# A change to a kernel

A Trainium2 kernel in Tile for eight cores. Each change is traced through the code before it is run; then its result is given, and at the end why.

## The inputs

From the reference program:

~~~python
kernel_name = 'mk_adaln_ffn_d2_seqx_r8_6ee376'
~~~

The reference program's inputs, by name, type and shape, before any split over the cores:

~~~text
x: bfloat16 [32, 128, 128]
fside_BxS_0: bfloat16 [32, 128]
cond_1024: bfloat16 [32, 128]
L0_cond_coeffs: bfloat16 [3, 3, 3]
L0_ffn_Wg: bfloat16 [128, 8]
L0_ffn_bg: bfloat16 [8]
L0_ffn_W1: bfloat16 [8, 128, 256]
L0_ffn_b1: bfloat16 [8, 256]
L0_ffn_W2: bfloat16 [8, 256, 128]
L0_ffn_b2: bfloat16 [8, 128]
L1_cond_Wx: bfloat16 [128, 128]
L1_cond_Wh: bfloat16 [128, 128]
L1_cond_b: bfloat16 [128]
L1_ffn_ln_scale: bfloat16 [128]
L1_ffn_ln_bias: bfloat16 [128]
L1_ffn_gate_w: bfloat16 [8, 128]
L1_ffn_Wg: bfloat16 [8, 128, 256]
L1_ffn_Wu: bfloat16 [8, 128, 256]
L1_ffn_Wd: bfloat16 [8, 256, 128]
L1_ffn_sWg: bfloat16 [128, 256]
L1_ffn_sWu: bfloat16 [128, 256]
L1_ffn_sWd: bfloat16 [256, 128]
~~~

## The kernel

This version passes the check below. Parts that the changes do not touch are left out, as marked.

~~~python
import numpy as np
import ml_dtypes
from concourse import bass, mybir
F32 = mybir.dt.float32
BF = mybir.dt.bfloat16
FP16 = mybir.dt.float16
AF = mybir.ActivationFunctionType
OP = mybir.AluOpType
AX = mybir.AxisListType
E = 8
D = 128
NB = 32
W = 2 * NB
SWEEPS = 5
TOL = 2.0 ** -9
POOL_I = ((), (4, 6))
def input_shard_spec():
    b = ("core_a", "core_b", "hbm")
    return {
        "x": (b, None, None),
        "fside_BxS_0": (b, None),
        "cond_1024": (b, None),
    }
def _bc(ap, n):
    return ap.unsqueeze(len(ap.shape)).to_broadcast(list(ap.shape) + [n])
def _top2_gates(nc, pool, pre, lg, inv_t, eps, gt, w):
    v = nc.vector
    t3 = lambda n: pool.tile([128, 2, E], F32, name=pre + n)
    t2 = lambda n: pool.tile([128, 2], F32, name=pre + n)
    z, s2, rd = t2("z"), t2("s2"), t2("rd")
    mx, d, th, sel, den, ex, es = (t3(n) for n in "mx d th sel den ex es".split())
    for r in range(2):
        v.max(out=mx[:, r, :], in_=lg[:, r, :])
    yield
    w.tensor_tensor(d[:], lg, _bc(mx[:, :, 0], E), OP.subtract)
    v.tensor_tensor(sel[:], lg, _bc(mx[:, :, 1], E), OP.is_ge)
    yield
    nc.scalar.activation(th[:], d[:], AF.Tanh, scale=0.5 * inv_t)
    yield
    w.tensor_scalar(den[:], th[:], -1.0, 1.0, OP.mult, OP.add)
    yield
    v.reciprocal(den[:], den[:])
    w.tensor_scalar(ex[:], th[:], 1.0, None, OP.add)
    yield
    w.tensor_tensor(ex[:], ex[:], den[:], OP.mult)
    yield
    w.tensor_tensor(es[:], ex[:], sel[:], OP.mult)
    yield
    v.tensor_reduce(z[:], ex[:], AX.X, OP.add)
    v.tensor_reduce(s2[:], es[:], AX.X, OP.add)
    yield
    v.scalar_tensor_tensor(rd[:], z[:], float(eps), s2[:], OP.mult, OP.add)
    yield
    v.reciprocal(rd[:], rd[:])
    yield
    w.tensor_tensor(gt, es[:], _bc(rd[:], E), OP.mult)
    yield
def kernel(tc, ins, outs):
    nc = tc.nc
    out = outs[0]
    v, s, pe, g = nc.vector, nc.scalar, nc.tensor, nc.gpsimd
# ... lines 62 to 73 left out
    with tc.sbuf_pool(name="const", bufs=1) as cp, tc.sbuf_pool(name="work", bufs=1) as wp, \
            tc.sbuf_pool(name="rot", bufs=3) as rp, tc.psum_pool(name="ps", bufs=1) as pp:
        def bank(i, shape=(128, 512), dt=F32, name="bk"):
            return pp.tile(list(shape), dt, name=name, tag=f"k{i}", bufs=1)
        s.preload_act_table(AF.Gelu)
        f, c = ins["fside_BxS_0"], ins["cond_1024"]
        FC = [cp.tile([36, 128], BF, name=f"FC{i}") for i in range(2)]
        nc.sync.dma_start(out=FC[1][:], in_=c[:, :].unsqueeze(1).to_broadcast([4, 9, 128]))
        CT = cp.tile([128, 152], BF, name="CT")
        nc.scalar.dma_start(out=CT[:], in_=const_d[:])
        nc.sync.dma_start(out=FC[0][:], in_=f[:, :].unsqueeze(1).to_broadcast([4, 9, 128]))
        I = CT[:, 0:128]
        mk = CT[0:36, 128:152].bitcast(F32)
        cf = cp.tile([36, 3], BF, name="cf")
# ... lines 88 to 90 left out
        X = [cp.tile([128, 2, D], BF, name=f"X{h}") for h in range(2)]
        xv_ = [ins["x"][2 * h:2 * h + 2, :, :].flatten().rearrange("(p r d) -> p r d", p=128, r=2) for h in range(2)]
        Wx = cp.tile([128, 128], BF, name="Wx")
        Wh = cp.tile([128, 128], BF, name="Wh")
        nc.scalar.dma_start(out=X[0][:], in_=xv_[0])
        nc.scalar.dma_start(out=Wx[:], in_=ins["L1_cond_Wx"][:, :])
        dz = cp.tile([128, 512], BF, name="dz")
        v.memset(dz[:], 0.0)
        bpad = cp.tile([128, 128], BF, name="bpad")
        v.memset(bpad[:], 0.0)
        bgp = cp.tile([128, 2, E], BF, name="bgp")
# ... lines 102 to 104 left out
        W1 = cp.tile([128, E, 256], BF, name="W1")
        W2 = cp.tile([128, E, 2, D], BF, name="W2")
        w1v = ins["L0_ffn_W1"][:, :, :].rearrange("e d h -> d e h")
        w2v = ins["L0_ffn_W2"][:, :, :].rearrange("e (p c) d -> p e c d", c=2)
        b1r = cp.tile([8, 256], BF, name="b1r")
        b2r = cp.tile([8, D], BF, name="b2r")
# ... lines 111 to 117 left out
        Wg0 = cp.tile([128, E], BF, name="Wg0")
        nc.gpsimd.dma_start(out=Wg0[:], in_=ins["L0_ffn_Wg"][:, :])
        nc.gpsimd.dma_start(out=bgp[0:1, :, :], in_=ins["L0_ffn_bg"][:].unsqueeze(0).to_broadcast([2, E]).unsqueeze(0))
        hc4 = cp.tile([4, 128], BF, name="hc4")
        nc.gpsimd.dma_start(out=hc4[:], in_=c[:, :])
        gw = cp.tile([128, 8], BF, name="gw")
        ln = cp.tile([128, 2], BF, name="ln")
# ... lines 125 to 128 left out
        Wg = cp.tile([128, 9, 256], BF, name="Wg")
        Wu = cp.tile([128, 9, 256], BF, name="Wu")
        Wd = cp.tile([128, 9, 2, D], BF, name="Wd")
# ... lines 132 to 137 left out
        e0 = cp.tile([128, 128], BF, name="e0")
        v.memset(e0[:], 0.0)
        v.memset(e0[0:1, :], 1.0)
        ones16 = cp.tile([128, 256], BF, name="ones16")
        v.memset(ones16[:], 1.0)
        one1 = cp.tile([128, 1], FP16, name="one1")
        v.memset(one1[:], 1.0 / 128)
        epst = cp.tile([128, 1], F32, name="epst")
        v.memset(epst[:], 1e-5)
        Cm = cp.tile([128, 128], BF, name="Cm")
        g.tensor_scalar(Cm[:], I, 1.0 / 128, None, OP.subtract)
        mh = cp.tile([128, 2], F32, name="mh")
        g.memset(mh[:], -0.5)
        m128 = cp.tile([128, 128], F32, name="m128")
        g.memset(m128[:], 1.0 / 128)
        F36 = cp.tile([36, 3, 128], BF, name="F36")
        G36 = cp.tile([36, 2, 256], BF, name="G36")
        b1T = cp.tile([128, 2, 8], F32, name="b1T")
        h0T = cp.tile([128, 4], FP16, name="h0T")
# ... lines 157 to 159 left out
        for h, z in enumerate((a, b)):
            z.h = h
            z.xT = cp.tile([128, 256], BF, name=f"xT{h}")
            z.dW = cp.tile([128, 256], BF, name=f"dW{h}")
            z.gt0 = cp.tile([128, 2, E], F32, name=f"gtA{h}")
            z.gt1 = cp.tile([128, 2, E], F32, name=f"gtB{h}")
            z.yT = cp.tile([128, 256], BF, name=f"yT{h}")
            z.xp = cp.tile([128, 256], FP16, name=f"xp{h}")
            z.H = cp.tile([128, 256], FP16, name=f"H{h}")
            z.ends = [cp.tile([128, 2, NB + 1], FP16, name=f"end{h}{i}") for i in range(2)]
            z.mine = cp.tile([128, 2, D], BF, name=f"mine{h}")
            z.yp, z.u, z.hh, z.oe, z.pr = None, {}, {}, {}, {}
        y1 = [wp.tile([36, 128], BF, name=f"y1{i}") for i in range(2)]
        y2 = [wp.tile([36, 128], BF, name=f"y2{i}") for i in range(2)]
        def warm(n, k=0, cols=512):
            wz = bank(k, name="wz")
            for _ in range(n):
                pe.matmul(wz[:, 0:cols], dz[:, 0:128], dz[:, 0:cols], start=True, stop=True)
        def powers():
            s.activation(y1[0][:], FC[0][:], AF.Identity, scale=mk[:, 0:1], bias=mk[:, 1:2])
            s.activation(y2[0][:], FC[0][:], AF.Identity, scale=mk[:, 2:3], bias=mk[:, 3:4])
            v.tensor_scalar(y1[1][:], FC[1][:], mk[:, 4:5], mk[:, 5:6], OP.mult, OP.add)
            v.tensor_scalar(y2[1][:], FC[1][:], mk[:, 6:7], mk[:, 7:8], OP.mult, OP.add)
            gtab(0)
            gtab(1)
            for i in (2, 1, 0):
                v.scalar_tensor_tensor(F36[:, i, :], y1[0][:], cf[:, i:i + 1], y2[0][:], OP.mult, OP.mult)
        def gtab(n):
            gv = G36[:, n // 2].rearrange("p (c n q) -> p n c q", c=2, n=2)[:, n % 2]
            v.scalar_tensor_tensor(gv, y1[1][:].rearrange("p (q c) -> p c q", c=2), mk[:, 8 + n:9 + n],
                                   y2[1][:].rearrange("p (q c) -> p c q", c=2), OP.mult, OP.mult)
        def transp(z):
            wps = bank((1, 4)[z.h], (128, 256), BF, name="wps")
            for r in range(2):
                pe.transpose(wps[:, r * 128:(r + 1) * 128], X[z.h][:, r, :], I)
            s.copy(z.xT[:], wps[:])
        def cond(z):
# ... lines 197 to 202 left out
            ta = wp.tile([128, 256], F32, name=f"ta{h}")
# ... lines 204 to 211 left out
        def router0(z):
# ... lines 213 to 216 left out
            for r in range(2):
                pe.matmul(lp[:, r, :], z.dW[:, r * 128:(r + 1) * 128], Wg0[:], start=False, stop=r == 1,
                          skip_group_check=True)
            lg = wp.tile([128, 2, E], F32, name=f"lg{h}")
            v.tensor_copy(lg[:], lp[:])
            yield
            yield from _top2_gates(nc, wp, f"a{h}", lg[:], 1.0 / 5.0, 1e-9, z.gt0[:], (v, g)[z.h])
            z.gb = wp.tile([128, 2, E], BF, name=f"gb0{h}")
            (v, g)[z.h].tensor_copy(z.gb[:], z.gt0[:])
            yield
        def gates_t(z):
            gTp = bank((6, 7)[z.h], (8, 256), name="gTp")
            for r in range(2):
                pe.matmul(gTp[:, r * 128:(r + 1) * 128], z.gb[:, r, :], I, start=True, stop=True)
            z.gT = wp.tile([8, 256], BF, name=f"gT{z.h}")
            v.tensor_copy(z.gT[:], gTp[:])
        def up0(z, e):
            z.u[e] = bank(e % 2, (128, 2, 256), name="u")
            z.hh[e] = rp.tile([128, 2, 256], BF, name="h0", tag="h0", bufs=5)
            for cc in range(2):
                pe.matmul(z.u[e][:, cc, :], W1[:, e, cc::2], z.dW[:], start=True, stop=True)
        def gelu0(z, e, cc):
            s.activation(z.hh[e][:, cc, :], z.u[e][:, cc, :], AF.Gelu, bias=b1T[:, cc, e:e + 1])
        def down0(z, e):
            if e >= 6:
                z.oe[e] = bank(((3, 4), (2, 3))[z.h][e - 6], (128, 2, D), name="oe")
                dst = z.oe[e]
            else:
                if e % 2 == 0:
                    z.oe[e] = bank(((3, 4, 2), (2, 3, 4))[z.h][e // 2], (128, 2, 2, D), name="oe")
                dst = z.oe[e - e % 2][:, e % 2]
            hh = z.hh.pop(e)
            for r in range(2):
                for cc in range(2):
                    pe.matmul(dst[:, r, :], hh[:, cc, r * 128:(r + 1) * 128], W2[:, e, cc, :],
                              start=cc == 0, stop=cc == 1)
        def prod0(z, e):
            n = 1 if e >= 6 else 2
            z.pr[e] = rp.tile([128, n, 2, D], BF, name="pr", tag="pr")
            gv_ = z.gt0[:, :, e:e + n].rearrange("p r e -> p e r")
            src = z.oe.pop(e)[:]
            v.tensor_tensor(z.pr[e][:], src.unsqueeze(1) if n == 1 else src, _bc(gv_, D), OP.mult)
        def accum0(z, e):
            if z.yp is None:
                z.yp = bank(7, (128, 256), name="yp")
            pr = z.pr.pop(e)
            for k in range(1 if e >= 6 else 2):
                for r in range(2):
                    pe.matmul(z.yp[:, r * 128:(r + 1) * 128], pr[:, k, r, :], I, start=e + k + r == 0, stop=False,
                              skip_group_check=True)
        def experts0(z):
            up0(z, 0)
            yield
            for e in range(E):
                gelu0(z, e, 0)
                if e + 1 < E:
                    up0(z, e + 1)
                else:
                    up0(b, 0)
                if e == 6:
# ... lines 277 to 283 left out
                gelu0(z, e, 1)
                z.u.pop(e)
                if 0 < e < 7:
                    down0(z, e - 1)
# ... lines 288 to 293 left out
        def tail0(z):
            accum0(z, 4)
            yield
            pe.matmul(z.yp[:], b2r[:], z.gT[:], start=False, stop=False, skip_group_check=True)
            accum0(z, 6)
            yield
# ... lines 300 to 304 left out
            for ch in range(2):
                pe.matmul(z.ps[:, 2 * ch:2 * ch + 2], Wx[:], yv[:, ch], start=False, stop=False, skip_group_check=True)
                yield
            xp = bank(6 if z.h == 0 else 1, (128, 256), name="xp")
            pe.matmul(xp[:], Wx[:], z.xT[:], start=True, stop=False)
            pe.matmul(xp[:], bpad[:], ones16[:], start=False, stop=False)
            pe.matmul(xp[:], Wx[:], z.yT[:], start=False, stop=True)
            v.tensor_scalar(z.xp[:], xp[:], 60000.0, -60000.0, OP.min, OP.max)
            yield
        def classes(ap):
            return ap.rearrange("p (c n q ch) -> p ch c n q", c=2, n=2, ch=2)
        def sweep_bank(z, stop, k):
            ps = bank(k, (128, 8, 2, NB), name="step")
            xv = classes(z.xT[:])
            for ch in range(2):
                pe.matmul(ps[:, 2 * ch:2 * ch + 2], Wx[:], xv[:, ch], start=ch == 0, stop=False, skip_group_check=True)
            pe.matmul(ps[:, 0:4], bpad[:], ones16[:], start=False, stop=stop, skip_group_check=True)
            return ps
        def cls(ap, k):
            return ap.rearrange("p (c n q ch) -> p c ch n q", c=2, n=2, ch=2)[:, k % 2, k // 2]
        def steps(z, ps, prev, last, end, mid=None):
            for k in range(4):
                if prev is not None:
                    pe.matmul(ps[:, k], Wh[:], prev, start=False, stop=True, skip_group_check=True)
                if last:
                    dst = cls(z.H[:], k)
                elif k == 3:
                    dst = end[:, :, 1:1 + NB]
                else:
                    st = rp.tile([128, 2, NB], FP16, name="st", tag=f"st{z.h}")
                    dst = st[:]
                if k == 3 and mid:
                    mid()
                s.activation(dst, ps[:, k], AF.Tanh)
                prev = dst
                yield
        def guess(z):
            yield from steps(z, sweep_bank(z, True, 2 + z.h), None, False, z.ends[1])
        def fill(z, ps):
            xv = classes(z.xp[:])
            for ch in range(2):
                pe.matmul(ps[:, 2 * ch:2 * ch + 2], I, xv[:, ch], start=ch == 0, stop=False, skip_group_check=True)
        def rnn(z):
            for w in range(SWEEPS):
                h0, h1 = (slice(4 * q, 4 * q + 4) for q in (w % 2, 1 - w % 2))
                yield from steps(z, z.ps[:, h0], z.ends[(w + 1) % 2][:, :, 0:NB], w == SWEEPS - 1, z.ends[w % 2],
                                 (lambda: fill(z, z.ps[:, h1])) if w < SWEEPS - 1 else None)
        def verify(zs):
            d = wp.tile([128, 2, 2, NB - 1], F32, name="vd")
            cn = wp.tile([128, 2], F32, name="vc")
            for z in zs:
                v.tensor_tensor(d[:, z.h], cls(z.H[:], 3)[:, :, 0:NB - 1], z.ends[SWEEPS % 2][:, :, 1:NB], OP.subtract)
                v.tensor_reduce(cn[:, z.h:z.h + 1], d[:, z.h].rearrange("p n q -> p (n q)"), AX.X, OP.max,
                                apply_absolute_value=True)
                v.tensor_scalar(cn[:, z.h:z.h + 1], cn[:, z.h:z.h + 1], TOL, None, OP.is_le)
                yield
            vp = b.rl[0:1, 300:301]
            for z in zs:
                pe.matmul(vp, cn[:, z.h:z.h + 1], m128[:, 0:1], start=False, stop=z.h == 1, skip_group_check=True)
            bad = wp.tile([1, 1], mybir.dt.int32, name="bad")
            v.tensor_scalar(bad[:], vp, 2.0, None, OP.is_lt)
            a.flag = nc.values_load(bad[:], skip_runtime_bounds_check_because="only compared with 0")
            yield
        def redo(zs, k):
            wg, wu = (t[:].rearrange("p e (j c) -> p c e j", c=2) for t in (Wg, Wu))
            flat = lambda ap: ap.rearrange("p a j -> p (a j)")
            with tc.If(a.flag != 0):
                for z in zs:
                    st = z.ends[SWEEPS % 2]
                    with tc.For_i(0, NB, 1):
                        ps = bank(k, (128, 8, 2, NB), name="step")
                        fill(z, ps)
                        prev = st[:, :, 0:NB]
                        for q in range(4):
                            pe.matmul(ps[:, q], Wh[:], prev, start=False, stop=True, skip_group_check=True)
                            prev = cls(z.H[:], q)
                            s.activation(prev, ps[:, q], AF.Tanh)
                        v.tensor_copy(st[:, :, 1:1 + NB], prev)
                    fgt = wp.tile([128, 2, 9], F32, name=f"fw{z.h}")
                    drain(router1(z, k, v, fgt[:, :, 0:E], "f"))
                    v.memset(fgt[:, :, E:E + 1], 1.0 - z.h)
                    sa = wp.tile([128, 2, D], F32, name=f"fa{z.h}")
                    yb = bank(k, (128, 2, D), name="fy")
                    for r in range(2):
                        pe.matmul(yb[:, r, :], z.yT[:, r * 128:(r + 1) * 128], I, start=True, stop=True)
                    v.tensor_copy(sa[:], yb[:])
                    fg = wp.tile([128, 2, 256], BF, name=f"fg{z.h}")
                    ft = wp.tile([128, 2, 256], BF, name=f"ft{z.h}")
                    with tc.For_i(0, 9, 1) as e:
                        gp = bank(k, (128, 2, 256), name="fgp")
                        for cc in range(2):
                            pe.matmul(gp[:, cc, :], flat(wg[:, cc, bass.ds(e, 1), :]), z.H[:], start=True, stop=True)
                        s.activation(fg[:], gp[:], AF.Silu)
                        up = bank(k, (128, 2, 256), name="fup")
                        for cc in range(2):
                            pe.matmul(up[:, cc, :], flat(wu[:, cc, bass.ds(e, 1), :]), z.H[:], start=True, stop=True)
                        v.tensor_tensor(ft[:], fg[:], up[:], OP.mult)
                        po = bank(k, (128, 2, D), name="fo")
                        for r in range(2):
                            for cc in range(2):
                                pe.matmul(po[:, r, :], ft[:, cc, r * 128:(r + 1) * 128],
                                          flat(Wd[:, bass.ds(e, 1), cc, :]), start=cc == 0, stop=cc == 1)
                        for r in range(2):
                            v.scalar_tensor_tensor(sa[:, r, :], po[:, r, :], fgt[:, r, bass.ds(e, 1)], sa[:, r, :],
                                                   OP.mult, OP.add)
                    if z.h == 0:
                        v.tensor_tensor(z.mine[:], sa[:], X[0][:], OP.add)
                        continue
                    hi, lo = fix[:, 0], fix[:, 1]
                    sv = sa[:].rearrange("p r d -> p (r d)")
                    v.tensor_copy(hi, sv)
                    v.tensor_tensor(lo, sv, hi, OP.subtract)
                    v.memset(z.yT[:], 0.0)
                    v.memset(Wd[:, 0:E], 0.0)
        def consts1():
            gs = cp.tile([128, 8], F32, name="gs")
            g.tensor_tensor(gs[:], gw[:], ln[:, 0:1].to_broadcast([128, 8]), OP.mult)
            gp = cp.tile([128, 2, 8], BF, name="gsp")
            g.tensor_copy(gp[:, 0], gs[:])
            g.tensor_tensor(gp[:, 1], gs[:], gp[:, 0], OP.subtract)
            lnb = cp.tile([128, 128], BF, name="lnb")
# ... lines 426 to 429 left out
            pe.matmul(cps[:, 0], Cm[:], gp[:, 1], start=False, stop=True, skip_group_check=True)
            pe.matmul(cps[:, 1], lnb[:], gw[:], start=False, stop=True, skip_group_check=True)
            yield
            v.tensor_copy(Rt[:, 0:8], cps[:, 0])
            v.tensor_tensor(Rt[:, 8:16], cps[:, 0], Rt[:, 0:8], OP.subtract)
            v.tensor_copy(cb[:], cps[:, 1])
            yield
        fix = cp.tile([128, 2, 256], BF, name="fix")
        g.memset(fix[:], 0.0)
        Rt = cp.tile([128, 16], BF, name="Rt")
        cb = cp.tile([128, 8], F32, name="cb")
        def router1(z, k, w, gt, pre=""):
            h = f"{pre}{z.h}"
            bk = z.rl = bank(k, name="rl")
            hc, rl = bk[:, 0:256], bk[:, 256:274].rearrange("p (r x) -> p r x", r=2)
            pe.matmul(hc, Cm[:], z.H[:], start=True, stop=True, skip_group_check=True)
            yield
            sq = wp.tile([128, 256], FP16, name=f"sq{h}")
            s.activation(sq[:], hc, AF.Square)
            yield
            for r in range(2):
                cs = slice(r * 128, (r + 1) * 128)
                pe.matmul(rl[:, r, 0:8], z.H[:, cs], Rt[:, 0:8], start=False, stop=False, skip_group_check=True)
                pe.matmul(rl[:, r, 0:8], z.H[:, cs], Rt[:, 8:16], start=False, stop=True, skip_group_check=True)
            for r in range(2):
                pe.matmul(rl[:, r, 8:9], sq[:, r * 128:(r + 1) * 128], one1[:], start=False, stop=True,
                          skip_group_check=True)
            yield
            var = wp.tile([128, 2], F32, name=f"var{h}")
            s.activation(var[:], rl[:, :, 8], AF.Identity, bias=epst[:])
            yield
            g.tensor_tensor(var[:], var[:], mh[:], OP.pow)
            yield
            lg = wp.tile([128, 2, E], F32, name=f"lgb{h}")
            for r in range(2):
                v.scalar_tensor_tensor(lg[:, r, :], rl[:, r, 0:8], var[:, r:r + 1], cb[:], OP.mult, OP.add)
            yield
            yield from _top2_gates(nc, wp, f"b{h}", lg[:], 1.0, 1e-5, gt, w)
        class L1:
            def __init__(self, z):
                self.z, h = z, z.h
                self.order = ([8] + list(range(8)), list(range(8)) + [8])[h]
                self.gb, self.ub = ((0, 2), (2, 0))[h], ((1, 3), (3, 1))[h]
                self.gp, self.up, self.sg, self.t, self.oe = {}, {}, {}, {}, {}
                z.pend, z.acc = {}, None
            def G(self, i):
                p = self.gp[i] = bank(self.gb[i % 2], (128, 2, 256), name="gp")
                for cc in range(2):
                    pe.matmul(p[:, cc, :], Wg[:, self.order[i], cc::2], self.z.H[:], start=True, stop=True)
            def U(self, i):
                p = self.up[i] = bank(self.ub[i % 2], (128, 2, 256), name="up")
                for cc in range(2):
                    pe.matmul(p[:, cc, :], Wu[:, self.order[i], cc::2], self.z.H[:], start=True, stop=True)
            def S(self, i):
                self.sg[i] = rp.tile([128, 2, 256], BF, name="sg", tag="sg")
                s.activation(self.sg[i][:], self.gp.pop(i)[:], AF.Silu)
            def T(self, i):
                t = self.t[i] = rp.tile([128, 2, 256], BF, name="t1", tag="t1", bufs=4)
                if i in POOL_I[self.z.h]:
                    us = rp.tile([128, 2, 256], BF, name="us", tag="us")
                    s.copy(us[:], self.up.pop(i)[:])
                    g.tensor_tensor(t[:], self.sg.pop(i)[:], us[:], OP.mult)
                else:
                    v.tensor_tensor(t[:], self.sg.pop(i)[:], self.up.pop(i)[:], OP.mult)
            def acc(self):
                z = self.z
                z.acc = bank(7, (128, 2, D), name="acc")
                for r in range(2):
                    pe.matmul(z.acc[:, r, :], z.yT[:, r * 128:(r + 1) * 128], I, start=r == 0, stop=False,
                              skip_group_check=True)
                for q in range(2 * z.h):
                    pe.matmul(z.acc[:].rearrange("p r d -> p (r d)"), I, fix[:, q], start=False, stop=False,
                              skip_group_check=True)
            def D(self, i):
                e, t = self.order[i], self.t.pop(i)
                if e < 8 and e % 2 == 0:
                    self.oe[e // 2] = bank(4 + e // 2 % 2, (128, 2, 2, D), name="oe1")
                for r in range(2):
                    for cc in range(2):
                        dst = self.z.acc[:, r, :] if e == 8 else self.oe[e // 2][:, e % 2, r, :]
                        pe.matmul(dst, t[:, cc, r * 128:(r + 1) * 128], Wd[:, e, cc, :], start=e < 8 and cc == 0,
                                  stop=e < 8 and cc == 1, skip_group_check=e == 8)
            def P(self, k):
                p = self.z.pend[k] = rp.tile([128, 2, 2, D], BF, name="pr1", tag="pr")
                gv_ = self.z.gt1[:, :, 2 * k:2 * k + 2].rearrange("p r e -> p e r")
                v.tensor_tensor(p[:], self.oe.pop(k)[:], _bc(gv_, D), OP.mult)
            def A(self, k):
                p = self.z.pend.pop(k)
                for q in range(2):
                    pe.matmul(self.z.acc[:].rearrange("p r d -> p (r d)"), I, p[:, q].rearrange("p r d -> p (r d)"),
                              start=False, stop=k == 3 and q == 1, skip_group_check=True)
            def fin(self):
                v.tensor_tensor(self.z.mine[:], self.z.acc[:], X[self.z.h][:], OP.add)
        def ship(z):
            h = z.h
            every = cp.tile([128, 8, 256], BF, name=f"every{h}")
            with tc.collective(replica_groups=[list(range(8))], shared_outs=[every[:]], sems=1) as cc_:
                (recv,) = cc_.sems
                cc_.remote_dma_broadcast_einops(every[:], z.mine[:].rearrange("p r d -> p (r d)"), remote_sem=recv,
                                                repeat="R p f -> S p R f")
                cc_.wait_inc(recv, 16, acquire=[every[:]])
            ov = out[:, :, :].rearrange("(R h n) t d -> h R (n t d)", R=8, h=2)[h].rearrange("R (p f) -> p R f", p=128)
            nc.sync.dma_start(out=ov, in_=every[:])
        def step(gen, n=1):
            ok = True
            for _ in range(n):
                ok = next(gen, 0) is None
            return ok
        def drain(*gens):
            gens = list(gens)
            while gens:
                gens = [q for q in gens if step(q)]
        ET = mybir.EngineType
        with tc.manual_schedule(engines={ET.PE, ET.Activation, ET.DVE}):
            warm(8)
            powers()
            transp(a)
            ca, cb_, ga, gb = cond(a), cond(b), guess(a), guess(b)
            step(ca)
            step(ga)
# ... lines 550 to 553 left out
            step(ga)
            step(gb)
            step(ca)
            b1p = bank(1, (128, 2, 8), name="b1p")
# ... lines 558 to 612 left out
            def gl(e):
                gelu0(b, e, 0)
                gelu0(b, e, 1)
                b.u.pop(e)
# ... lines 617 to 636 left out
            work = {
                (4, 0): (lambda: down0(b, 2), lambda: drain(rtb), lambda: step(cs, 2)),
                (4, 1): (lambda: up0(b, 5),),
                (5, 0): (lambda: down0(b, 3), lambda: prod0(b, 0)),
                (5, 1): (lambda: up0(b, 6), lambda: gates_t(b)),
                (6, 0): (lambda: down0(b, 4), lambda: prod0(b, 2)),
                (6, 1): (lambda: up0(b, 7), lambda: accum0(b, 0)),
                (7, 0): (lambda: down0(b, 5), lambda: prod0(b, 4)),
                (7, 1): (lambda: down0(b, 6), lambda: prod0(b, 6)),
            }
            for e, cc in work:
                gelu0(b, e, cc)
                step(ra)
                for w in work[e, cc]:
                    w()
            s.preload_act_table(AF.Silu)
# ... lines 653 to 655 left out
            step(ra)
            b.ps = sweep_bank(b, False, 6)
            step(tb, 3)
            step(ra)
            step(tb)
            step(rb)
            step(ra)
            step(tb)
            step(rb)
            step(ra)
            step(tb)
            while step(ra):
                step(rb)
                warm(1, 4, 256)
            vf, ra_, rb_ = verify((a, b)), router1(a, 7, g, a.gt1[:]), router1(b, 6, g, b.gt1[:])
            la, lb = L1(a), L1(b)
            step(ra_)
            la.G(0)
            step(ra_)
            step(rb)
            la.U(0)
            step(ra_, 2)
            la.S(0)
            step(rb)
            la.G(1)
            step(ra_)
            for n in range(18):
                i, odd = divmod(n, 2)
                if n:
                    step(rb)
                if odd:
                    la.T(i)
                    if i < 8:
                        la.U(i + 1)
                elif n:
                    la.S(i)
                    if i < 8:
                        la.G(i + 1)
                    la.D(i - 1)
                else:
                    la.acc()
                if n in (9, 13, 17):
                    la.P(n // 4 - 2)
                if n in (12, 16):
                    la.A(n // 4 - 3)
                if 0 < n:
                    step(ra_, 2)
            drain(rb)
            step(rb_)
            la.D(8)
            la.P(3)
            lb.G(0)
            lb.U(0)
            la.A(2)
            step(vf, 2)
            step(rb_)
            step(vf)
            step(rb_)
            la.A(3)
            la.fin()
            redo((a, b), 0)
            ship(a)
            lb.acc()
            for i in range(9):
                lb.S(i)
                if i < 8:
                    lb.G(i + 1)
                if i:
                    lb.D(i - 1)
                step(rb_, 3)
                lb.T(i)
                if i < 8:
                    lb.U(i + 1)
                if i == 3:
                    drain(rb_)
                    lb.P(0)
                if i in (4, 6, 8):
                    lb.P(i // 2 - 1)
                if i in (4, 6, 8):
                    lb.A(i // 2 - 2)
            lb.D(8)
            lb.A(3)
            lb.fin()
            ship(b)
~~~

## The check

Each version is built for the chip and then run in the instruction-level simulator with its race detector on. The run must end, and the outputs must be finite and agree with the reference within bounds. A version can fail by a data race, a semaphore race, a deadlock, NaN or inf, wrong values, a read of memory that it has not written, or a refusal by the build. The simulator fills memory that was never written with NaN and refuses most reads of bytes that still belong to an earlier tile. Tile gives a tile its slot at its first write; tiles of one tag take their slots in the order in which the code first writes them, while other ready work may be reordered; a deadlock over slots is found when the kernel is built.

## Change 1, to the kernel above

~~~diff
--- before.py
+++ after.py
@@ -13,7 +13,7 @@
 W = 2 * NB
 SWEEPS = 5
 TOL = 2.0 ** -9
-POOL_I = ((), (4, 6))
+POOL_I = ((4, 6), (3, 5, 7))
 def input_shard_spec():
     b = ("core_a", "core_b", "hbm")
     return {
@@ -23,7 +23,7 @@
     }
 def _bc(ap, n):
     return ap.unsqueeze(len(ap.shape)).to_broadcast(list(ap.shape) + [n])
-def _top2_gates(nc, pool, pre, lg, inv_t, eps, gt, w):
+def _top2_gates(nc, pool, pre, lg, inv_t, eps, gt, w, fine=False):
     v = nc.vector
     t3 = lambda n: pool.tile([128, 2, E], F32, name=pre + n)
     t2 = lambda n: pool.tile([128, 2], F32, name=pre + n)
@@ -33,6 +33,8 @@
         v.max(out=mx[:, r, :], in_=lg[:, r, :])
     yield
     w.tensor_tensor(d[:], lg, _bc(mx[:, :, 0], E), OP.subtract)
+    if fine:
+        yield
     v.tensor_tensor(sel[:], lg, _bc(mx[:, :, 1], E), OP.is_ge)
     yield
     nc.scalar.activation(th[:], d[:], AF.Tanh, scale=0.5 * inv_t)
@@ -40,6 +42,8 @@
     w.tensor_scalar(den[:], th[:], -1.0, 1.0, OP.mult, OP.add)
     yield
     v.reciprocal(den[:], den[:])
+    if fine:
+        yield
     w.tensor_scalar(ex[:], th[:], 1.0, None, OP.add)
     yield
     w.tensor_tensor(ex[:], ex[:], den[:], OP.mult)
@@ -55,6 +59,58 @@
     yield
     w.tensor_tensor(gt, es[:], _bc(rd[:], E), OP.mult)
     yield
+class Plan:
+    ENGINES = ("PE", "ACT", "DVE", "Pool")
+    LAT = 180
+    OWN = {"PE": 0, "ACT": 60, "DVE": 120, "Pool": 100}
+    HOLD = {"PE": 100, "ACT": 200, "DVE": 0, "Pool": 0}
+    def __init__(self):
+        self.tasks = {}
+    def add(self, name, engine, dur, deps, prio, fn, *args):
+        self.tasks[name] = (engine, dur, [d for d in deps if d and d != name], prio, fn, args)
+    def run(self, done):
+        ts = self.tasks
+        known = lambda d: d in ts
+        deps = {n: [d for d in t[2] if known(d)] for n, t in ts.items()}
+        end, free, left = {}, dict.fromkeys(self.ENGINES, 0), dict(ts)
+        def lat(d, n):
+            return self.OWN.get(ts[d][0], 0) if ts[d][0] == ts[n][0] else self.LAT
+        def est(n, memo):
+            if n not in memo:
+                en = ts[n][0]
+                t = max(free.values()) if en == "ALL" else free[en]
+                if en == "ALL":
+                    t = 0
+                for d in deps[n]:
+                    e = end[d] if d in end else est(d, memo) + ts[d][1]
+                    t = max(t, e + lat(d, n))
+                memo[n] = t
+            return memo[n]
+        while left:
+            memo = {}
+            ready = [n for n in left if all(d in end for d in deps[n])]
+            urgent = [n for n in left if ts[n][3] == 0 and ts[n][0] in self.ENGINES]
+            ok = []
+            for n in ready:
+                en, dur, _, prio = ts[n][:4]
+                t = est(n, memo)
+                if prio and en in self.HOLD and any(
+                        ts[u][0] == en and t + dur > est(u, memo) + self.HOLD[en] and est(u, memo) >= t - 1 and
+                        est(u, memo) < t + dur for u in urgent):
+                    continue
+                ok.append((t, prio, n))
+            ok = ok or [(est(n, memo), ts[n][3], n) for n in ready]
+            t0 = min(ok)[0]
+            en = ts[min(ok)[2]][0]
+            t, prio, n = min((o for o in ok if ts[o[2]][0] == en and o[0] <= t0 + 40), key=lambda o: (o[1], o[0]))
+            fn, args = left.pop(n)[4:]
+            end[n] = t + ts[n][1]
+            if en == "ALL":
+                for q in free:
+                    free[q] = max(free[q], t) + ts[n][1]
+            else:
+                free[en] = end[n]
+            fn(*args)
 def kernel(tc, ins, outs):
     nc = tc.nc
     out = outs[0]
@@ -252,7 +308,7 @@
                               start=cc == 0, stop=cc == 1)
         def prod0(z, e):
             n = 1 if e >= 6 else 2
-            z.pr[e] = rp.tile([128, n, 2, D], BF, name="pr", tag="pr")
+            z.pr[e] = rp.tile([128, n, 2, D], BF, name="pr", tag="pr", bufs=6)
             gv_ = z.gt0[:, :, e:e + n].rearrange("p r e -> p e r")
             src = z.oe.pop(e)[:]
             v.tensor_tensor(z.pr[e][:], src.unsqueeze(1) if n == 1 else src, _bc(gv_, D), OP.mult)
@@ -322,48 +378,63 @@
             return ps
         def cls(ap, k):
             return ap.rearrange("p (c n q ch) -> p c ch n q", c=2, n=2, ch=2)[:, k % 2, k // 2]
-        def steps(z, ps, prev, last, end, mid=None):
+        def guess(z):
+            ps = sweep_bank(z, True, 2 + z.h)
+            prev = None
             for k in range(4):
-                if prev is not None:
+                if k:
                     pe.matmul(ps[:, k], Wh[:], prev, start=False, stop=True, skip_group_check=True)
-                if last:
-                    dst = cls(z.H[:], k)
-                elif k == 3:
-                    dst = end[:, :, 1:1 + NB]
-                else:
-                    st = rp.tile([128, 2, NB], FP16, name="st", tag=f"st{z.h}")
-                    dst = st[:]
-                if k == 3 and mid:
-                    mid()
-                s.activation(dst, ps[:, k], AF.Tanh)
-                prev = dst
+                prev = z.ends[1][:, :, 1:1 + NB]
+                if k < 3:
+                    prev = rp.tile([128, 2, NB], FP16, name="st", tag=f"st{z.h}")[:]
+                s.activation(prev, ps[:, k], AF.Tanh)
                 yield
-        def guess(z):
-            yield from steps(z, sweep_bank(z, True, 2 + z.h), None, False, z.ends[1])
         def fill(z, ps):
             xv = classes(z.xp[:])
             for ch in range(2):
                 pe.matmul(ps[:, 2 * ch:2 * ch + 2], I, xv[:, ch], start=ch == 0, stop=False, skip_group_check=True)
+        def rmm(z, n):
+            w, k = divmod(n, 4)
+            prev = z.prev if k else z.ends[(w + 1) % 2][:, :, 0:NB]
+            pe.matmul(z.ps[:, 4 * (w % 2) + k], Wh[:], prev, start=False, stop=True, skip_group_check=True)
+        def rfill(z, w):
+            fill(z, z.ps[:, 4 - 4 * (w % 2):8 - 4 * (w % 2)])
+        def rtanh(z, n):
+            w, k = divmod(n, 4)
+            if w == SWEEPS - 1:
+                z.prev = cls(z.H[:], k)
+            elif k == 3:
+                z.prev = z.ends[w % 2][:, :, 1:1 + NB]
+            else:
+                z.prev = rp.tile([128, 2, NB], FP16, name="st", tag=f"st{z.h}")[:]
+            s.activation(z.prev, z.ps[:, 4 * (w % 2) + k], AF.Tanh)
         def rnn(z):
-            for w in range(SWEEPS):
-                h0, h1 = (slice(4 * q, 4 * q + 4) for q in (w % 2, 1 - w % 2))
-                yield from steps(z, z.ps[:, h0], z.ends[(w + 1) % 2][:, :, 0:NB], w == SWEEPS - 1, z.ends[w % 2],
-                                 (lambda: fill(z, z.ps[:, h1])) if w < SWEEPS - 1 else None)
-        def verify(zs):
-            d = wp.tile([128, 2, 2, NB - 1], F32, name="vd")
-            cn = wp.tile([128, 2], F32, name="vc")
-            for z in zs:
-                v.tensor_tensor(d[:, z.h], cls(z.H[:], 3)[:, :, 0:NB - 1], z.ends[SWEEPS % 2][:, :, 1:NB], OP.subtract)
-                v.tensor_reduce(cn[:, z.h:z.h + 1], d[:, z.h].rearrange("p n q -> p (n q)"), AX.X, OP.max,
-                                apply_absolute_value=True)
-                v.tensor_scalar(cn[:, z.h:z.h + 1], cn[:, z.h:z.h + 1], TOL, None, OP.is_le)
+            for n in range(4 * SWEEPS):
+                z.n = n + 1
+                rmm(z, n)
+                if n % 4 == 3 and n // 4 < SWEEPS - 1:
+                    rfill(z, n // 4)
+                rtanh(z, n)
                 yield
+        def verify(z):
+            d = wp.tile([128, 2, NB - 1], F32, name=f"vd{z.h}")
+            v.tensor_tensor(d[:], cls(z.H[:], 3)[:, :, 0:NB - 1], z.ends[SWEEPS % 2][:, :, 1:NB], OP.subtract)
+            yield
+            z.cn = wp.tile([128, 1], F32, name=f"vc{z.h}")
+            v.tensor_reduce(z.cn[:], d[:].rearrange("p n q -> p (n q)"), AX.X, OP.max, apply_absolute_value=True)
+            yield
+            v.tensor_scalar(z.cn[:], z.cn[:], TOL, None, OP.is_le)
+            yield
+        def verdict(zs):
             vp = b.rl[0:1, 300:301]
             for z in zs:
-                pe.matmul(vp, cn[:, z.h:z.h + 1], m128[:, 0:1], start=False, stop=z.h == 1, skip_group_check=True)
+                pe.matmul(vp, z.cn[:], m128[:, 0:1], start=False, stop=z.h == 1, skip_group_check=True)
+            yield
             bad = wp.tile([1, 1], mybir.dt.int32, name="bad")
             v.tensor_scalar(bad[:], vp, 2.0, None, OP.is_lt)
+            yield
             a.flag = nc.values_load(bad[:], skip_runtime_bounds_check_because="only compared with 0")
+            redo(zs, 0)
             yield
         def redo(zs, k):
             wg, wu = (t[:].rearrange("p e (j c) -> p c e j", c=2) for t in (Wg, Wu))
@@ -464,33 +535,32 @@
             for r in range(2):
                 v.scalar_tensor_tensor(lg[:, r, :], rl[:, r, 0:8], var[:, r:r + 1], cb[:], OP.mult, OP.add)
             yield
-            yield from _top2_gates(nc, wp, f"b{h}", lg[:], 1.0, 1e-5, gt, w)
+            yield from _top2_gates(nc, wp, f"b{h}", lg[:], 1.0, 1e-5, gt, w, pre == "")
         class L1:
             def __init__(self, z):
                 self.z, h = z, z.h
                 self.order = ([8] + list(range(8)), list(range(8)) + [8])[h]
                 self.gb, self.ub = ((0, 2), (2, 0))[h], ((1, 3), (3, 1))[h]
-                self.gp, self.up, self.sg, self.t, self.oe = {}, {}, {}, {}, {}
+                self.gp, self.up, self.us, self.sg, self.t, self.oe = {}, {}, {}, {}, {}, {}
                 z.pend, z.acc = {}, None
-            def G(self, i):
-                p = self.gp[i] = bank(self.gb[i % 2], (128, 2, 256), name="gp")
-                for cc in range(2):
-                    pe.matmul(p[:, cc, :], Wg[:, self.order[i], cc::2], self.z.H[:], start=True, stop=True)
-            def U(self, i):
-                p = self.up[i] = bank(self.ub[i % 2], (128, 2, 256), name="up")
-                for cc in range(2):
-                    pe.matmul(p[:, cc, :], Wu[:, self.order[i], cc::2], self.z.H[:], start=True, stop=True)
+            def G(self, i, cc):
+                if not cc:
+                    self.gp[i] = bank(self.gb[i % 2], (128, 2, 256), name="gp")
+                pe.matmul(self.gp[i][:, cc, :], Wg[:, self.order[i], cc::2], self.z.H[:], start=True, stop=True)
+            def U(self, i, cc):
+                if not cc:
+                    self.up[i] = bank(self.ub[i % 2], (128, 2, 256), name="up")
+                pe.matmul(self.up[i][:, cc, :], Wu[:, self.order[i], cc::2], self.z.H[:], start=True, stop=True)
             def S(self, i):
-                self.sg[i] = rp.tile([128, 2, 256], BF, name="sg", tag="sg")
+                self.sg[i] = rp.tile([128, 2, 256], BF, name="sg", tag="sg", bufs=8)
                 s.activation(self.sg[i][:], self.gp.pop(i)[:], AF.Silu)
+            def C(self, i):
+                self.us[i] = rp.tile([128, 2, 256], BF, name="us", tag="us", bufs=4)
+                s.copy(self.us[i][:], self.up.pop(i)[:])
             def T(self, i):
-                t = self.t[i] = rp.tile([128, 2, 256], BF, name="t1", tag="t1", bufs=4)
-                if i in POOL_I[self.z.h]:
-                    us = rp.tile([128, 2, 256], BF, name="us", tag="us")
-                    s.copy(us[:], self.up.pop(i)[:])
-                    g.tensor_tensor(t[:], self.sg.pop(i)[:], us[:], OP.mult)
-                else:
-                    v.tensor_tensor(t[:], self.sg.pop(i)[:], self.up.pop(i)[:], OP.mult)
+                t = self.t[i] = rp.tile([128, 2, 256], BF, name="t1", tag="t1", bufs=8)
+                e, up = (g, self.us) if i in POOL_I[self.z.h] else (v, self.up)
+                e.tensor_tensor(t[:], self.sg.pop(i)[:], up.pop(i)[:], OP.mult)
             def acc(self):
                 z = self.z
                 z.acc = bank(7, (128, 2, D), name="acc")
@@ -500,24 +570,22 @@
                 for q in range(2 * z.h):
                     pe.matmul(z.acc[:].rearrange("p r d -> p (r d)"), I, fix[:, q], start=False, stop=False,
                               skip_group_check=True)
-            def D(self, i):
-                e, t = self.order[i], self.t.pop(i)
-                if e < 8 and e % 2 == 0:
+            def D(self, i, r):
+                e, t = self.order[i], self.t[i]
+                if e < 8 and e % 2 == 0 and r == 0:
                     self.oe[e // 2] = bank(4 + e // 2 % 2, (128, 2, 2, D), name="oe1")
-                for r in range(2):
-                    for cc in range(2):
-                        dst = self.z.acc[:, r, :] if e == 8 else self.oe[e // 2][:, e % 2, r, :]
-                        pe.matmul(dst, t[:, cc, r * 128:(r + 1) * 128], Wd[:, e, cc, :], start=e < 8 and cc == 0,
-                                  stop=e < 8 and cc == 1, skip_group_check=e == 8)
+                for cc in range(2):
+                    dst = self.z.acc[:, r, :] if e == 8 else self.oe[e // 2][:, e % 2, r, :]
+                    pe.matmul(dst, t[:, cc, r * 128:(r + 1) * 128], Wd[:, e, cc, :], start=e < 8 and cc == 0,
+                              stop=e < 8 and cc == 1, skip_group_check=e == 8)
             def P(self, k):
-                p = self.z.pend[k] = rp.tile([128, 2, 2, D], BF, name="pr1", tag="pr")
+                p = self.z.pend[k] = rp.tile([128, 2, 2, D], BF, name="pr1", tag="pr", bufs=6)
                 gv_ = self.z.gt1[:, :, 2 * k:2 * k + 2].rearrange("p r e -> p e r")
                 v.tensor_tensor(p[:], self.oe.pop(k)[:], _bc(gv_, D), OP.mult)
-            def A(self, k):
-                p = self.z.pend.pop(k)
-                for q in range(2):
-                    pe.matmul(self.z.acc[:].rearrange("p r d -> p (r d)"), I, p[:, q].rearrange("p r d -> p (r d)"),
-                              start=False, stop=k == 3 and q == 1, skip_group_check=True)
+            def A(self, k, q):
+                p = self.z.pend[k]
+                pe.matmul(self.z.acc[:].rearrange("p r d -> p (r d)"), I, p[:, q].rearrange("p r d -> p (r d)"),
+                          start=False, stop=k == 3 and q == 1, skip_group_check=True)
             def fin(self):
                 v.tensor_tensor(self.z.mine[:], self.z.acc[:], X[self.z.h][:], OP.add)
         def ship(z):
@@ -667,73 +735,65 @@
             while step(ra):
                 step(rb)
                 warm(1, 4, 256)
-            vf, ra_, rb_ = verify((a, b)), router1(a, 7, g, a.gt1[:]), router1(b, 6, g, b.gt1[:])
-            la, lb = L1(a), L1(b)
-            step(ra_)
-            la.G(0)
-            step(ra_)
-            step(rb)
-            la.U(0)
-            step(ra_, 2)
-            la.S(0)
-            step(rb)
-            la.G(1)
-            step(ra_)
-            for n in range(18):
-                i, odd = divmod(n, 2)
-                if n:
-                    step(rb)
-                if odd:
-                    la.T(i)
-                    if i < 8:
-                        la.U(i + 1)
-                elif n:
-                    la.S(i)
-                    if i < 8:
-                        la.G(i + 1)
-                    la.D(i - 1)
-                else:
-                    la.acc()
-                if n in (9, 13, 17):
-                    la.P(n // 4 - 2)
-                if n in (12, 16):
-                    la.A(n // 4 - 3)
-                if 0 < n:
-                    step(ra_, 2)
-            drain(rb)
-            step(rb_)
-            la.D(8)
-            la.P(3)
-            lb.G(0)
-            lb.U(0)
-            la.A(2)
-            step(vf, 2)
-            step(rb_)
-            step(vf)
-            step(rb_)
-            la.A(3)
-            la.fin()
-            redo((a, b), 0)
-            ship(a)
-            lb.acc()
-            for i in range(9):
-                lb.S(i)
-                if i < 8:
-                    lb.G(i + 1)
-                if i:
-                    lb.D(i - 1)
-                step(rb_, 3)
-                lb.T(i)
-                if i < 8:
-                    lb.U(i + 1)
-                if i == 3:
-                    drain(rb_)
-                    lb.P(0)
-                if i in (4, 6, 8):
-                    lb.P(i // 2 - 1)
-                if i in (4, 6, 8):
-                    lb.A(i // 2 - 2)
-            lb.D(8)
-            lb.A(3)
-            lb.fin()
+            plan = Plan()
+            add = plan.add
+            last = 4 * SWEEPS - 1
+            for n in range(b.n, last + 1):
+                w, k = divmod(n, 4)
+                add(f"rm{n}", "PE", 33, [f"rt{n - 1}", f"rf{w - 1}"], 0, rmm, b, n)
+                if k == 3 and w < SWEEPS - 1:
+                    add(f"rf{w}", "PE", 132, [f"rm{n}"], 1, rfill, b, w)
+                add(f"rt{n}", "ACT", 104, [f"rm{n}"], 0, rtanh, b, n)
+            for z, nm in ((a, "a"), (b, "b")):
+                gen = router1(z, (5, 6)[z.h], g, z.gt1[:])
+                chain = [("PE", 131), ("ACT", 264), ("PE", 30), ("ACT", 146), ("Pool", 664), ("DVE", 276), ("DVE", 154),
+                         ("Pool", 167), ("DVE", 85), ("ACT", 107), ("Pool", 163), ("DVE", 169), ("Pool", 212),
+                         ("Pool", 176), ("Pool", 176), ("DVE", 170), ("DVE", 71), ("DVE", 81), ("Pool", 169)]
+                prev = f"rt{last}" if z.h else ""
+                for q, (en, dur) in enumerate(chain):
+                    add(f"q{nm}{q}", en, dur, [prev], 10 if z.h else 20, next, gen, None)
+                    prev = f"q{nm}{q}"
+                gen = verify(z)
+                prev = f"rt{last}" if z.h else ""
+                for q, dur in enumerate((133, 133, 69)):
+                    add(f"v{nm}{q}", "DVE", dur, [prev], 5 if z.h else 60, next, gen, None)
+                    prev = f"v{nm}{q}"
+                L = L1(z)
+                sh = L.order.index(8)
+                post = ["if"] if z.h else []
+                for i in range(9):
+                    pr = 100 * (1 + z.h) + 10 * i
+                    e = L.order[i]
+                    pool = i in POOL_I[z.h]
+                    war = (lambda t, j: f"{t}{nm}{j}" if j >= 0 else f"{t}a{9 + j}" if z.h else "")
+                    rd = (lambda j: war("C" if (j in POOL_I[z.h] if j >= 0 else 9 + j in POOL_I[0]) else "T", j))
+                    pg = post if e == 8 else []
+                    h = [f"rt{last}"] if z.h else []
+                    for cc in range(2):
+                        add(f"G{nm}{i}.{cc}", "PE", 131, h + pg + [war("S", i - 2), f"G{nm}{i}.0"], pr - 20, L.G, i, cc)
+                        add(f"U{nm}{i}.{cc}", "PE", 131, h + pg + [rd(i - 2), f"U{nm}{i}.0"], pr - 15, L.U, i, cc)
+                    add(f"S{nm}{i}", "ACT", 478, [f"G{nm}{i}.1", f"T{nm}{i - 8}"], pr, L.S, i)
+                    if pool:
+                        add(f"C{nm}{i}", "ACT", 478, [f"U{nm}{i}.1"], pr + 1, L.C, i)
+                    add(f"T{nm}{i}", "Pool" if pool else "DVE", 1107 if pool else 602,
+                        [f"S{nm}{i}", f"U{nm}{i}.1", f"C{nm}{i}", f"D{nm}{i - 8}.1"], pr, L.T, i)
+                    for r in range(2):
+                        dep = [f"T{nm}{i}", f"acc{nm}", f"D{nm}{i}.0", f"D{nm}{i - 1}.1"] + post
+                        if e < 8 and e % 2 == 0:
+                            k = e // 2
+                            dep += [f"P{nm}{k - 2}" if k >= 2 else f"Pa{k + 2}" if z.h else "qa5" if k == 1 else ""]
+                        add(f"D{nm}{i}.{r}", "PE", 131, dep, pr + 2, L.D, i, r)
+                    if e < 8 and e % 2:
+                        k = e // 2
+                        add(f"P{nm}{k}", "DVE", 602, [f"D{nm}{i}.1", f"q{nm}{len(chain) - 1}"], pr + 3, L.P, k)
+                        for q in range(2):
+                            add(f"A{nm}{k}.{q}", "PE", 131, [f"P{nm}{k}", f"A{nm}{k}.0", f"acc{nm}"], pr + 30, L.A, k, q)
+                add(f"acc{nm}", "PE", 131 + 262 * z.h, post + (["fina"] if z.h else []), 250 if z.h else 90, L.acc)
+                add(f"fin{nm}", "DVE", 335, [f"A{nm}{k}.1" for k in range(4)] + [f"D{nm}{sh}.1"], 0, L.fin)
+            gen = verdict((a, b))
+            add("w0", "PE", 100, ["va2", "vb2", "qb2"], 5, next, gen, None)
+            add("w1", "DVE", 65, ["w0"], 5, next, gen, None)
+            add("if", "ALL", 700, ["w1", "fina"], 0, next, gen, None)
+            add("ship", "Pool", 300, ["if"], 0, ship, a)
+            plan.run(f"rt{b.n - 1}")
             ship(b)
~~~

### Trace

1. Hunks in order.
 - `POOL_I` moves T of a's i=4,6 and b's i=3,5,7 to Pool.
 - `_top2_gates` gains two yields under `fine`.
 - `Plan` is a Python list scheduler that fixes emission order at build time.
 - Tag `pr` goes to 6 slots.
 - `steps` splits into `rmm`, `rfill`, `rtanh`. `verify` becomes per half, and `verdict` holds the matmul, the flag and `redo(zs, 0)`.
 - L1 splits G, U, D and A into halves. Tag `sg` has 8 slots, `us` 4, `t1` 8.
 - The tail becomes `plan.add` calls. `router1(a)` moves from bank 7 to bank 5.

2. RNN split. Take n=7: w=1, k=3. `rmm` writes `z.ps[:, 7]` and `rfill` refills `z.ps[:, 0:4]`. `rt7` writes `z.ends[1]`, and rm8 reads `z.ends[(2 + 1) % 2]`, which is `ends[1]`. The fill's start flag clears the written bits of all of bank 6. By the Trainium skill's PSUM page it clears bits and not data, so only a pending accumulation could suffer. `rf1` depends on rm7, the last accumulation into that half, and rm8 to rm11 name `rf1`. Step n=19 writes `cls(z.H[:], 3)` with no fill. `b.n` is set because rb was stepped earlier; names of finished steps are dropped by `known`.

3. Does the chain list match the yields? `router1` gives q0 PE, q1 ACT, q2 PE, q3 ACT, q4 Pool, q5 DVE. With `fine`, the gates give q6 max, q7 Pool, q8 DVE, q9 ACT, q10 Pool, q11 DVE, q12 to q14 Pool, q15 to q17 DVE, q18 Pool. That is 19, the list's length. `verify` has three yields for three durations, and `verdict` three for w0, w1, if.

4. Bank 5 serves a's router and oe1 of k=1. The last reader of `rl` is q5, and D of k=1 names `"qa5"`. k=3 names Pa1; b's k=0 and k=1 name Pa2 and Pa3. Which bank held a.ps is in left-out lines, but ra is exhausted before the plan. For bank 6, qb0 names rt19, the last read of b.ps. w0 follows qb2, so column 300 meets bits cleared by `hc` and its second matmul adds.

5. Banks 0 to 3 across the halves. Gb0 uses bank 2, last read by Sa7, and `war("S", -2)` gives Sa7. Gb1 uses bank 0 and names Sa8. Ub0 uses bank 3 and names Ta7; Ub1 uses bank 1 and names Ta8. For Pool trips `rd` names C, the actual PSUM reader. Pool therefore gets `self.us` in SBUF, never PSUM, which the skill's PSUM page demands.

6. Accumulation in bank 7. `acca` starts at r=0, and r=1 overwrites cleared bits. Every D and A names acc. `fina` waits for all four A and for D of e=8. `accb` names fina and if. G's second half also has a start flag, but its first half needs no later addition. Each D call completes its cc pair before another matmul is emitted.

7. Slots. `sg` at 8: Sa8 names Ta0. With slots freed in order, Sb8 would wait on an early tile, and Sb(i) wants Ta(i+1), which timing should put earlier. Is a later reader fatal? A first write waiting for a reader on another engine only stalls if nothing circles back. `t1` names D(i-8), and b's early T need a's D, all before fina. `pr`: four Pa tiles, then Pb only after if. `us`: the fifth copy wants Ta4. No circle appears. Growth is 5+4+1+3 KiB, small beside 208 KiB.

8. The conditional block. `redo(zs, 0)` first-writes bank 0, and Tile treats an If as one unit. What if bank 0 holds a b tile whose Silu is emitted after the block? Odd Gb trips use bank 0. Their deps are rt19, an S and the first half; only e=8 has `post`. No line forbids Gb3 before if and Sb3 after. That would circle: the block waits for Sb3, and Sb3 follows the block on ACT. Passing code only issued `lb.G(0)`, bank 2, before redo.

9. So the emitted order decides. Put rt19's end at 0. qb0 runs 180–311, qb1 491–755, qb2 935–965, w0 to 1065, w1 1245–1310, so if is at least 1490. Gb0 and Gb1 follow qb0. Sb0 runs about 755–1233, qb3 to 1379, Sb1 1379–1857. Gb3 can start only at 2037. If chosen at 1490 comes after Sb1 and before Gb3, so bank 0 is free. If fina is late, if may fall between Gb3 (2037) and Sb3 (about 2480), and then the build meets a cycle; after that bank 0 is free again until about 3137.

10. When is fina? ACT serves one Silu or copy per RNN step, about 580 ns, since HOLD admits a 478 ns task with under 200 ns of delay. Nine S, two C and the router tasks need about 13 such steps. Ta8 then ends near 7.9 µs and fina near 10 µs. With 15 or more remaining b steps, rt19 is near 8.5 µs or later, and if lands inside 1490–2037. With 13 it lands near 2700, also free; with 14 it lands close to the bad window. The exact `b.n` depends on left-out steps of ra, so this stays an estimate.

11. Other b work before the block: T and S touch `sg`, `t1`, banks 1 to 3 and not redo's tiles. b's D, which reads Wd, has `post`. `vp` is read by w1 before the block. `b.rl` is rebound inside redo, but the suspended router keeps its local `rl`.

12. Weighing. Values, written bits and bank handovers close on named deps. The one open place is bank 0 at `redo(zs, 0)`: safe where if precedes Gb3 or follows Sb3, and otherwise a deadlock at build. The estimate favours a free window, by `add("if", "ALL", 700, ["w1", "fina"], ...)` being chosen by start time. The forecast is a narrow pass, with deadlock as the alternative.

Verdict before the run: it passes the check (chance of passing: 54 in 100).

### Result

The version deadlocked.

~~~text
concourse.bass_interp.DeadlockException: Deadlock detected!
Tile step_1110 (needed by I-1097, BassTileConditionalBlock from kernel.py::442) is waiting for a slot of tag 'k0' of pool 'ps' (bufs=1); all of that tag's slots are held by gp_1081.
If the tiles on a line above must be live at the same time, raise bufs= for their tag or give some of them another tag.
Core 0, ins I-1306, InstTensorTensor from kernel.py::563 deadlocked waiting for instruction I-1097, BassTileConditionalBlock from kernel.py::442 to start in instruction I-1306
Core 0, ins I-1308, InstMatmult from kernel.py::553 deadlocked waiting for instruction I-1218, InstActivation from kernel.py::452 to complete in instruction I-1308
Core 0, ins I-1308, InstMatmult from kernel.py::553 deadlocked waiting for instruction I-1222, InstActivation from kernel.py::452 to complete in instruction I-1308
Core 0, ins I-1308, InstMatmult from kernel.py::553 deadlocked waiting for instruction I-1097, BassTileConditionalBlock from kernel.py::442 to start in instruction I-1308
Core 0, ins I-1309, InstMatmult from kernel.py::553 dea
~~~

## Trying a fix

Step 8 found this cycle. Tile step_1110 of the block I-1097 needs `k0`, held by gp_1081, an odd b trip whose Silu follows the block. `redo` needs a bank with no open tile there: bank 4, whose b tiles carry `post` and whose last a reader is Pa2.

~~~diff
--- before.py
+++ after.py
@@ -435,5 +435,5 @@
             yield
             a.flag = nc.values_load(bad[:], skip_runtime_bounds_check_because="only compared with 0")
-            redo(zs, 0)
+            redo(zs, 4)
             yield
         def redo(zs, k):
~~~

The last a tile in bank 4 is read by Pa2, which Aa2 and `fina` put before `if`; b's first oe1 there names `if` and Pa2. Thus the block's slot no longer depends on where a b Silu falls. The emitted order and PSUM total stay as they are. The remaining risk is a second fault behind this one, such as another slot cycle over `sg` or `t1`, whose counts appear sufficient, or a race in the new order. Chance of passing: 80 in 100.

The patched version passed the check.

The run confirms that moving the block's PSUM tiles to bank 4 cures the deadlock under the check; the patched version was not run on a chip. It does not show which trip of b held the slot. Nothing of the change is given up and no dependency is added: b's tiles in bank 4 already waited for `if`. By the printed dependencies bank 5 would also serve, since Pa3 precedes `fina` and b's D carries `post`.

## Why change 1 failed

The deciding rule, from the message and the check, is that a single slot passes on only after its holder's last reader, even when that reader is emitted later.

In the original kernel the fixed order protected bank 0: the only `lb` calls before `redo((a, b), 0)` were `lb.G(0)` and `lb.U(0)`, in banks 2 and 3.

On a chip. The build stops while the instructions are being ordered, so no program exists and nothing reaches a chip.

The trace in hindsight. Step 8 found the exact cycle and wrote that no line forbids it. Steps 9, 10 and 12 then set it aside on a hand timeline that assumed `if` would land while bank 0 was free. No printed dependency supports that. The planner picks by estimated start, and bank 0 is occupied again on every odd trip of b. Step 12's rule, safe where `if` precedes Gb3 or follows Sb3, is therefore false: Gb1 holds the bank until Sb1, and Gb5 and Gb7 take it again until Sb5 and Sb7, as step 9's own limit of about 3137 implies.

Step 10 weighed 13, 14 and 15 or more remaining b steps. The printed calls allow a wider range. `ra`, taken to be `rnn(a)`, has 20 yields and 12 printed calls, so the `while` loop succeeds at most 8 times. With two earlier `step(rb)` calls, `b.n` is at most 10, which leaves 10 to 18 steps. The cases of 10 to 12 were never considered. By step 10's own count of about 13 steps for a's work on ACT, Sa8, which Gb1 names, would then fall after `rt19`, and step 9's timeline, which leaves Sa8 out, would no longer hold. The exact count lies in left-out lines, so the missing edge should have carried the forecast.

Comparing bank 0 with bank 4, which the patched version uses, would have shown the difference: every D of b has `post`, but odd Gb trips with e below 8 do not.

Step 8 also omitted `lb.U(0)`, issued before `redo` in the passing kernel; it uses bank 3, so nothing changes.

To carry over. When a cost-driven planner replaces a fixed order around a conditional block, list each single-slot tag the block allocates and make sure that every holder's last reader is emitted before the block or its first write after it. A dependency, a fixed order or a reading of the order actually emitted closes that check; a start time estimated by hand does not.
